# A change to a kernel

A Trainium2 kernel in Tile for eight cores. Each change is traced through the code before it is run; then its result is given, and at the end why.

## The inputs

From the reference program:

~~~python
kernel_name = 'mk_macaron_d1_jaxref_r8_86ccf9'
~~~

The reference program's inputs, by name, type and shape, before any split over the cores:

~~~text
L0_attn_hidden_states: bfloat16 [8, 256, 256]
L0_attn_Wq: bfloat16 [256, 256]
L0_attn_Wk: bfloat16 [256, 64]
L0_attn_Wv: bfloat16 [256, 64]
L0_attn_Wo: bfloat16 [256, 256]
L0_ffn_W_fc: bfloat16 [1024, 256]
L0_ffn_W_proj: bfloat16 [256, 1024]
~~~

## The kernel

This version passes the check below.

~~~python
import numpy as np
from contextlib import ExitStack
import ml_dtypes
from concourse import bass, mybir
from concourse.masks import make_identity
BF = mybir.dt.bfloat16
F32 = mybir.dt.float32
ALU = mybir.AluOpType
ACTF = mybir.ActivationFunctionType
AX = mybir.AxisListType.X
ALL8 = ("core_a", "core_b", "hbm")
GROUPS = [list(range(8))]
EPS32 = float(np.finfo(np.float32).eps)
def input_shard_spec():
    return {
        "L0_attn_hidden_states": (ALL8, None, None),
        "L0_ffn_W_fc": (ALL8, None),
        "L0_ffn_W_proj": (None, ALL8),
    }
def rope_tables():
    freq = 1.0 / 10000.0 ** (np.arange(0, 8, 2, dtype=np.float32) / 8)
    ang = np.arange(256, dtype=np.float32)[None, :] * freq[:, None]
    cos, sin = np.cos(ang), np.sin(ang)
    tab = np.zeros((4, 32, 3, 256), np.float32)
    for e in range(8):
        c, s = cos[e // 2], sin[e // 2] * (1 if e % 2 else -1)
        tab[:, e, 0], tab[:, 16 + e, 0] = c, c
        tab[:, e, 1], tab[:, 16 + e, 1] = s, s
        tab[:, e, 2], tab[:, 16 + e, 2] = c, s
    tab[:, 8:16, 0] = 1.0
    tab[:, 8:16, 2] = 1.0
    return tab.reshape(128, 768).astype(ml_dtypes.bfloat16)
def kernel(tc, ins, outs):
    nc = tc.nc
    V, S, P, T = nc.vector, nc.scalar, nc.gpsimd, nc.tensor
    E = mybir.EngineType
    x_d, out = ins["L0_attn_hidden_states"], outs[0]
    table = nc.inline_tensor(rope_tables(), name="rope")
    with ExitStack() as es:
        one = es.enter_context(tc.sbuf_pool(name="one", bufs=1))
        psum = es.enter_context(tc.psum_pool(name="psum", bufs=2))
        def ps(tag, shape, dt=F32):
            return psum.tile(shape, dt, name=tag, tag=tag, bufs=dict(sc=4, mm=2, y=2)[tag])
        def sb(shape, dt, name):
            return one.tile(shape, dt, name=name)
        wfc = sb([128, 256], BF, "wfc")
        wpj = sb([128, 2, 128], BF, "wpj")
        x_in = sb([128, 2, 256], BF, "x_in")
        wq = sb([128, 2, 256], BF, "wq")
        wk = sb([128, 2, 64], BF, "wk")
        wv = sb([128, 2, 64], BF, "wv")
        wo = sb([128, 2, 256], BF, "wo")
        tab = sb([128, 3, 256], BF, "tab")
        cp = lambda ap: ap.rearrange("(c p) n -> p c n", p=128)
        nc.sync.dma_start(out=wfc[:], in_=ins["L0_ffn_W_fc"][:, :])
        nc.scalar.dma_start(out=wpj[:], in_=cp(ins["L0_ffn_W_proj"]))
        nc.sync.dma_start(out=x_in[:], in_=cp(x_d[0]))
        nc.sync.dma_start(out=wq[:], in_=cp(ins["L0_attn_Wq"]))
        nc.sync.dma_start(out=wk[:], in_=cp(ins["L0_attn_Wk"]))
        for c in range(2):
            nc.sync.dma_start(out=wo[:, c, :], in_=ins["L0_attn_Wo"].rearrange("(b c e) n -> c b e n", c=2, e=16)[c])
        nc.sync.dma_start(out=tab[:], in_=table[:, :].rearrange("p (k s) -> p k s", k=3))
        nc.sync.dma_start(out=wv[:], in_=cp(ins["L0_attn_Wv"]))
        es.enter_context(tc.manual_schedule(engines={E.PE, E.DVE, E.Activation, E.Pool}))
        S.preload_act_table_set("natural_log_exp_and_others")
        zero = sb([128, 512], BF, "zero")
        V.memset(zero[:], 0.0)
        cst = sb([128, 3], F32, "cst")
        V.memset(cst[:, 0:1], 4.0 * EPS32)
        V.memset(cst[:, 1:2], 1e-5)
        V.memset(cst[:, 2:3], -0.5)
        eps5 = cst[:, 1:2]
        def keep_warm(n):
            for _ in range(n):
                T.matmul(heat[:], lhsT=zero[:, 0:128], rhs=zero[:], start=True, stop=True)
        ident = sb([128, 128], BF, "ident")
        make_identity(nc, ident[:])
        ones = sb([128, 128], BF, "ones")
        mean1 = sb([128, 128], BF, "mean1")
        nsq = sb([128, 128], BF, "nsq")
        V.memset(ones[:], 1.0)
        V.memset(mean1[:], 1.0 / 256)
        V.memset(nsq[:], -1.0 / 128)
        wqx = sb([128, 2, 4, 4, 32], BF, "wqx")
        wkx = sb([128, 2, 2, 4, 32], BF, "wkx")
        wvc = sb([128, 2, 64], BF, "wvc")
        vaug = sb([128, 2, 4, 17], BF, "vaug")
        P.memset(wqx[:], 0.0)
        P.memset(wkx[:], 0.0)
        P.memset(vaug[:], 1.0)
        kz = sb([128, 4, 2, 128], BF, "kz")
        P.memset(kz[:], 0.0)
        ev1 = sb([128, 8, 2, 128], BF, "ev1")
        ev2 = sb([128, 8, 256], BF, "ev2")
        w1l = sb([128, 2, 128], BF, "w1l")
        w2l = sb([128, 256], BF, "w2l")
        def mm(shape, dt=F32):
            return ps("mm", shape, dt)
        def transpose2(dst, src, eng, w=128):
            tp = mm([128, 2, w], BF)
            for c in range(2):
                T.transpose(tp[:, c, :], src(c), ident[0:w, 0:w])
            (S.copy if eng is S else V.tensor_copy)(dst, tp[:])
        class Tern:
            def __init__(self, w3, name):
                self.w3 = w3
                self.sg, self.ab, self.sw, self.m = (sb([128, 64, 4], BF, f"{n}_{name}") for n in ("sg", "ab", "sw", "m"))
                self.q = sb([128, 256], BF, f"q_{name}")
                self.count = 64
                self.tot = sb([128, 4], F32, f"tot_{name}")
                self.sc = sb([128, 4], BF, f"sc_{name}")
                self.scb = self.sc[:].unsqueeze(1).to_broadcast([128, 64, 4])
            def act(self):
                S.activation(self.sg[:].rearrange("p e g -> p g e"), self.w3, ACTF.Sign)
                S.activation(self.ab[:].rearrange("p e g -> p g e"), self.w3, ACTF.Abs, scale=2.0)
            def total(self):
                V.tensor_reduce(self.tot[:], self.w3, axis=AX, op=ALU.add, apply_absolute_value=True)
            def act_sum(self):
                S.activation(self.sg[:].rearrange("p e g -> p g e"), self.w3, ACTF.Sign)
                for g in range(4):
                    S.activation(self.ab[:, :, g], self.w3[:, g, :], ACTF.Abs, scale=2.0, accum_out=self.tot[:, g:g + 1])
                self.count = 128
            def scale(self):
                V.tensor_scalar(self.sc[:], self.tot[:], 1.0 / self.count, 1e-8, op0=ALU.mult, op1=ALU.max)
            def signed(self):
                V.tensor_tensor(self.sw[:], self.sg[:], self.scb, op=ALU.mult)
            def mask(self):
                V.tensor_tensor(self.m[:], self.ab[:], self.scb, op=ALU.is_gt)
            def final(self, c):
                gs = slice(2 * c, 2 * c + 2)
                V.tensor_tensor(self.part(c).rearrange("p (g e) -> p e g", g=2), self.m[:, :, gs], self.sw[:, :, gs], op=ALU.mult)
            def part(self, c):
                return self.q[:, c * 128:(c + 1) * 128]
        fc = Tern(wfc[:].rearrange("p (g e) -> p g e", g=4), "fc")
        pj = Tern(wpj[:].rearrange("p c (g e) -> p (c g) e", g=2), "pj")
        xcT = sb([128, 2, 2, 128], BF, "xcT")
        xc = sb([128, 2, 256], BF, "xc")
        dg = sb([128, 2, 128], BF, "dg")
        class Ln1:
            def __init__(self, ck):
                self.ck = ck
                self.st, self.mv = sb([128, 6], F32, f"st_{ck}"), sb([128, 2], F32, f"mv_{ck}")
            def stats(self):
                V.bn_stats(self.st[:], x_in[:, self.ck, :])
            def aggr(self):
                V.bn_aggr(self.mv[:], self.st[:])
            def center(self):
                V.tensor_scalar(xc[:, self.ck, :], x_in[:, self.ck, :], self.mv[:, 0:1], None, op0=ALU.subtract)
            def floor(self):
                ve, c4 = sb([128, 1], F32, f"ve_{self.ck}"), sb([128, 1], F32, f"c4_{self.ck}")
                P.tensor_scalar(ve[:], self.mv[:, 1:2], 1e-5, None, op0=ALU.add)
                P.tensor_tensor(c4[:], ve[:], ve[:], op=ALU.mult)
                P.tensor_scalar(dg[:, self.ck, :], ident[:], c4[:], 1024 * EPS32, op0=ALU.mult, op1=ALU.mult)
            def transp(self, eng):
                transpose2(xcT[:, self.ck, :, :], lambda c: xc[:, self.ck, c * 128:(c + 1) * 128], eng)
        ln = [Ln1(0), Ln1(1)]
        cm = sb([128, 384], BF, "cm")
        def col_means():
            cps = mm([128, 384])
            for w_, o_, n_ in ((wq, 0, 256), (wk, 256, 64), (wv, 320, 64)):
                for c in range(2):
                    T.matmul(cps[:, o_:o_ + n_], lhsT=mean1[:], rhs=w_[:, c, :], start=c == 0, stop=c == 1)
            S.copy(cm[:], cps[:])
        cmq = cm[:, 0:256].rearrange("p (g j e) -> p j g e", g=4, j=4)
        cmk = cm[:, 256:320].rearrange("p (g e) -> p g e", g=4)
        def less(eng, dst, src, m):
            eng.tensor_tensor(dst, src, m, op=ALU.subtract)
        def prep_k():
            for c in range(2):
                srk = wk[:, c, :].rearrange("p (g e) -> p g e", g=4)
                dst = wkx[:, :, c, :, :]
                less(P, dst[:, 0, :, 0:16], srk, cmk)
                less(P, dst[:, 0, :, 16:24], srk[:, :, 0:8], cmk[:, :, 0:8])
                for par in range(2):
                    twice = lambda ap: ap[:, :, 1 - par:8:2].unsqueeze(2).to_broadcast([128, 4, 2, 4])
                    less(P, dst[:, 1, :, :].rearrange("p g (k e) -> p g k e", k=2)[:, :, :, par:8:2], twice(srk), twice(cmk))
        def prep_q(c):
            src = wq[:, c, :].rearrange("p (g j e) -> p j g e", g=4, j=4)
            less(V, wqx[:, c, :, :, 0:16], src, cmq)
            for par in range(2):
                less(P, wqx[:, c, :, :, 16 + par:24:2], src[:, :, :, 1 - par:8:2], cmq[:, :, :, 1 - par:8:2])
        def prep_v(c):
            less(V, wvc[:, c, :], wv[:, c, :], cm[:, 320:384])
        woc = sb([128, 2, 256], BF, "woc")
        wos = sb([128, 2], F32, "wos")
        def prep_o():
            V.tensor_reduce(wos[:], wo[:], axis=AX, op=ALU.add)
            V.tensor_scalar(wos[:], wos[:], 1.0 / 256, None, op0=ALU.mult)
            for c in range(2):
                V.tensor_scalar(woc[:, c, :], wo[:, c, :], wos[:, c:c + 1], None, op0=ALU.subtract)
        class Ffn:
            def __init__(self, xT, w, name):
                self.xT, self.w, self.name = xT, w, name
                self.r1, self.h, self.hh = (sb([128, 8, w], BF, f"{n}_{name}") for n in ("r1", "h", "hh"))
                self.z = {}
                self.x2q = sb([128, 2, w], BF, f"x2q_{name}")
            def cols(self, k):
                return slice(0, self.w) if k is None else slice(64 * k, 64 * k + 64)
            def up(self, half, tag="mm", k=None):
                cs = self.cols(k)
                z = self.z[half, k] = ps(tag, [128, 4, cs.stop - cs.start])
                for r in range(4):
                    for c in range(2):
                        T.matmul(z[:, r, :], lhsT=ev1[:, 4 * half + r, c, :], rhs=self.xT[:, c, cs], start=c == 0, stop=c == 1)
            def relu(self, half, eng, k=None):
                dst, src = self.r1[:, 4 * half:4 * half + 4, self.cols(k)], self.z[half, k][:]
                if eng is S:
                    S.activation(dst, src, ACTF.Relu)
                else:
                    V.tensor_scalar(dst, src, 0.0, None, op0=ALU.max)
            def times_self(self, eng, dst, src, half, k):
                at = (slice(None), slice(4 * half, 4 * half + 4), self.cols(k))
                if eng is S:
                    S.activation(dst[at], src[at], ACTF.Square)
                else:
                    eng.tensor_tensor(dst[at], src[at], src[at], op=ALU.mult)
            def square(self, half, eng=None, k=None):
                self.times_self(eng or V, self.h, self.r1, half, k)
            def square2(self, half, eng=None, k=None):
                self.times_self(eng or V, self.hh, self.h, half, k)
            def down_t(self, half):
                if half == 0:
                    self.y = ps("y", [128, 2, self.w])
                    T.matmul(self.y[:], lhsT=zero[:, 0:128], rhs=zero[:, 0:2 * self.w], start=True, stop=False)
                for r in range(4 * half, 4 * half + 4):
                    for d in range(2):
                        T.matmul(self.y[:, d, :], lhsT=ev2[:, r, d * 128:(d + 1) * 128], rhs=self.h[:, r, :],
                                 start=False, stop=r == 7 and d == 1)
            def power_t(self, half, ck):
                if half == 0:
                    self.ms = ps("sc", [128, self.w])
                    T.matmul(self.ms[:], lhsT=ones[:], rhs=dg[:, ck, :], start=True, stop=False)
                for r in range(4 * half, 4 * half + 4):
                    T.matmul(self.ms[:], lhsT=ones[:], rhs=self.hh[:, r, :], start=False, stop=r == 7)
            def squares(self, k=None, eng=P):
                cs = self.cols(k)
                eng.tensor_tensor(self.x2q[:, :, cs], self.xT[:, :, cs], self.xT[:, :, cs], op=ALU.mult)
            def variance(self):
                self.vg = ps("sc", [self.w, 2])
                for c in range(2):
                    T.matmul(self.vg[:, 1:2], lhsT=self.x2q[:, c, :], rhs=mean1[:, 0:1], start=c == 0, stop=c == 1)
            def power(self, half):
                for r in range(4 * half, 4 * half + 4):
                    T.matmul(self.vg[:, 0:1], lhsT=self.hh[:, r, :], rhs=ones[:, 0:1], start=r == 0, stop=r == 7)
            def down(self, half, tag="y"):
                if half == 0:
                    self.y = ps(tag, [self.w, 256])
                for r in range(4 * half, 4 * half + 4):
                    T.matmul(self.y[:], lhsT=self.h[:, r, :], rhs=ev2[:, r, :], start=r == 0, stop=r == 7)
            def floor(self):
                ve, self.c4 = sb([self.w, 1], F32, f"ve_{self.name}"), sb([self.w, 1], F32, f"c4_{self.name}")
                V.tensor_scalar(ve[:], self.vg[:, 1:2], 1e-5, None, op0=ALU.add)
                V.scalar_tensor_tensor(self.c4[:], ve[:], 4.0 * EPS32, ve[:], op0=ALU.mult, op1=ALU.mult)
            def factor(self):
                l, self.f = (sb([self.w, 1], F32, f"{n}_{self.name}") for n in ("fl", "f"))
                S.activation(l[:], self.vg[:, 0:1], ACTF.Ln, scale=4.0 / 1024, bias=self.c4[:])
                S.activation(self.f[:], l[:], ACTF.Exp, scale=-0.5)
            def add(self, dst, res):
                V.scalar_tensor_tensor(dst, self.y[:], self.f[:], res, op0=ALU.mult, op1=ALU.add)
        u1 = sb([128, 2, 2, 128], BF, "u1")
        x1T = sb([128, 2, 2, 128], BF, "x1T")
        xnT = sb([128, 2, 2, 128], BF, "xnT")
        x1c = sb([128, 2, 2, 128], BF, "x1c")
        qsb = sb([128, 4, 256], BF, "qsb")
        f1 = [Ffn(xcT[:, ck, :, :], 128, f"1{ck}") for ck in range(2)]
        rows = {}
        def row_ln(key, src, **kw):
            l = rows[key] = sb([128, 128], F32, f"rl_{key}")
            S.activation(l[:], src, ACTF.Ln, **kw)
        def row_exp(key):
            f = sb([128, 128], F32, f"rf_{key}")
            S.activation(f[:], rows[key][:], ACTF.Exp, scale=-0.5)
            rows[key] = f[:].unsqueeze(1).to_broadcast([128, 2, 128])
        def f_ln(ck):
            row_ln(f"f{ck}", f1[ck].ms[:], scale=4.0 / 1024)
        def f_exp(ck):
            row_exp(f"f{ck}")
        def half_ffn(ck):
            V.tensor_tensor(u1[:, ck, :, :], f1[ck].y[:], rows[f"f{ck}"], op=ALU.mult)
        def residual(ck):
            V.tensor_tensor(x1T[:, ck, :, :], u1[:, ck, :, :], xcT[:, ck, :, :], op=ALU.add)
        sq, m2 = (sb([128, 2, 2, 128], BF, "sq"), sb([128, 2, 128], BF, "m2"))
        mps, e2 = [None, None], [None, None]
        def mean(ck, tag):
            mps[ck] = ps(tag, [128, 128])
            for c in range(2):
                T.matmul(mps[ck][:], lhsT=mean1[:], rhs=u1[:, ck, c, :], start=c == 0, stop=c == 1)
        def sq_x(ck, eng):
            if eng is S:
                S.activation(sq[:, ck, :, :], x1T[:, ck, :, :], ACTF.Square)
            else:
                V.tensor_tensor(sq[:, ck, :, :], x1T[:, ck, :, :], x1T[:, ck, :, :], op=ALU.mult)
        def sq_mean(ck):
            S.activation(m2[:, ck, :], mps[ck][:], ACTF.Square)
        def var(ck, tag):
            e2[ck] = ps(tag, [128, 128])
            for c in range(2):
                T.matmul(e2[ck][:], lhsT=mean1[:], rhs=sq[:, ck, c, :], start=c == 0, stop=False)
            T.matmul(e2[ck][:], lhsT=nsq[:], rhs=m2[:, ck, :], start=False, stop=True)
        def n_ln(ck):
            row_ln(f"n{ck}", e2[ck][:], bias=eps5)
        def n_exp(ck):
            row_exp(f"n{ck}")
        def center_x(ck):
            V.tensor_tensor(x1c[:, ck, :, :], x1T[:, ck, :, :], mps[ck][:].unsqueeze(1).to_broadcast([128, 2, 128]), op=ALU.subtract)
        def norm_x(ck):
            P.tensor_tensor(xnT[:, ck, :, :], x1T[:, ck, :, :], rows[f"n{ck}"], op=ALU.mult)
        tabn = sb([128, 2, 3, 128], F32, "tabn")
        def table_k(ck):
            V.tensor_tensor(tabn[:, ck, 0:2, :], tab[:, 0:2, ck * 128:(ck + 1) * 128], rows[f"n{ck}"], op=ALU.mult)
        def table_q(ck):
            P.tensor_tensor(tabn[:, ck, 2, :], tab[:, 2, ck * 128:(ck + 1) * 128], rows[f"n{ck}"][:, 0, :], op=ALU.mult)
        x1t = sb([128, 2, 256], BF, "x1t")
        def residual_t(ck):
            xt = ps("y", [128, 256])
            T.matmul(xt[:], lhsT=ident[:], rhs=x_in[:, ck, :], start=True, stop=False)
            for c in range(2):
                T.matmul(xt[:, c * 128:(c + 1) * 128], lhsT=u1[:, ck, c, :], rhs=ident[:], start=False, stop=c == 1)
            S.copy(x1t[:, ck, :], xt[:])
        kps, qps, vps = [None, None], [None, None], [None, None]
        def proj_k(ck, tag):
            kps[ck] = ps(tag, [128, 2, 128])
            for ab in range(2):
                for c in range(2):
                    T.matmul(kps[ck][:, ab, :], lhsT=wkx[:, ab, c, :, :], rhs=x1T[:, ck, c, :], start=c == 0, stop=c == 1)
        def proj_q(ck, n, *tags):
            qps[ck] = []
            for j0 in range(0, 4, n):
                t = ps(tags[j0 // n], [128, n, 128])
                for j in range(n):
                    for c in range(2):
                        T.matmul(t[:, j, :], lhsT=wqx[:, c, j0 + j, :, :], rhs=x1T[:, ck, c, :], start=c == 0, stop=c == 1)
                qps[ck].append(t)
        def proj_v(ck, tag, eng):
            vps[ck] = ps(tag, [128, 64])
            for c in range(2):
                T.matmul(vps[ck][:], lhsT=xnT[:, ck, c, :], rhs=wvc[:, c, :], start=c == 0, stop=c == 1)
            (S.copy if eng is S else V.tensor_copy)(vaug[:, ck, :, 0:16], vps[ck][:].rearrange("p (g e) -> p g e", g=4))
        ktmp = sb([128, 2, 2, 128], BF, "ktmp")
        def rope_k(ck):
            V.tensor_tensor(ktmp[:, ck, :, :], kps[ck][:], tabn[:, ck, 0:2, :], op=ALU.mult)
        def add_k(ck, g, eng):
            row = slice(32 * g, 32 * g + 32)
            eng.tensor_tensor(kz[row, g, ck, :], ktmp[row, ck, 0, :], ktmp[row, ck, 1, :], op=ALU.add)
        def rope_q(ck, k):
            n = 4 // len(qps[ck])
            V.tensor_tensor(qsb[:, n * k:n * k + n, ck * 128:(ck + 1) * 128], qps[ck][k][:], tabn[:, ck, 2:3, :].to_broadcast([128, n, 128]), op=ALU.mult)
        CH = [(0, 128), (128, 64), (192, 64)]
        pt = [sb([128, 2, 4, 4, w], BF, f"pt_{i}") for i, (_, w) in enumerate(CH)]
        def score(i, g, t0=0):
            s0, w = CH[i]
            n = 128 // w
            t = ps("sc", [128, n, 4, w])
            for k in range(n):
                T.matmul(t[:, k, :, :], lhsT=kz[:, g, t0 + k, :], rhs=qsb[:, :, s0:s0 + w], start=True, stop=True)
            S.activation(pt[i][:, t0:t0 + n, g, :, :], t[:], ACTF.Exp, scale=0.25)
        o = [None] * 3
        onT2, x2T2, x2, every, fin = ([sb(shape, dt, f"{n}_{f}") for f in range(2)] for n, shape, dt in (
            ("onT", [128, 2, 128], BF), ("x2T", [128, 2, 128], BF), ("x2", [128, 256], F32), ("every", [128, 8, 256], BF), ("fin", [128, 256], BF)))
        half_of = lambda t, i: t[s0_f(i)][:, :, CH[i][0] % 128:CH[i][0] % 128 + CH[i][1]]
        s0_f = lambda i: CH[i][0] // 128
        onT, x2T = [half_of(onT2, i) for i in range(3)], [half_of(x2T2, i) for i in range(3)]
        f2 = [Ffn(x2T2[f][:], 128, f"2{f}") for f in range(2)]
        def pv(i, g):
            w = CH[i][1]
            if g == 0:
                o[i] = ps("y", [128, w // 8, 17])
            for b in range(2):
                for c in range(w // 64):
                    for tch in range(2):
                        lhsT = pt[i][:, tch, g, 2 * b + c, :] if w == 128 else pt[i][:, tch, g, 2 * b:2 * b + 2, :].rearrange("p c s -> p (c s)")
                        T.matmul(o[i][:, 8 * c + 2 * g + b, :], lhsT=lhsT, rhs=vaug[:, tch, g, :], start=tch == 0, stop=tch == 1)
        def inv_o(i):
            rec = sb([128, CH[i][1] // 8], F32, f"rec_{i}")
            V.reciprocal(rec[:], o[i][:, :, 16])
            return rec
        def norm_o(i, rec):
            n = CH[i][1] // 8
            on = sb([128, n, 16], BF, f"on_{i}")
            V.tensor_tensor(on[:], o[i][:, :, 0:16], rec[:].unsqueeze(2).to_broadcast([128, n, 16]), op=ALU.mult)
            return on[:].rearrange("p h e -> p (h e)")
        def turn_o(i, onf):
            if CH[i][1] == 128:
                transpose2(onT[i], lambda c: onf[:, c * 128:(c + 1) * 128], V)
            else:
                tp = mm([128, 128], BF)
                T.transpose(tp[:], onf, ident[:])
                V.tensor_copy(onT[i], tp[:].rearrange("p (c s) -> p c s", c=2))
        def proj_t(i):
            s0, w = CH[i]
            xp = mm([128, 2, w])
            for d in range(2):
                for c in range(2):
                    T.matmul(xp[:, d, :], lhsT=woc[:, c, d * 128:(d + 1) * 128], rhs=onT[i][:, c, :], start=c == 0, stop=c == 1)
            V.tensor_tensor(x2T[i], xp[:], x1c[:, s0 // 128, :, s0 % 128:s0 % 128 + w], op=ALU.add)
        def proj(f):
            y2 = ps("y", [128, 256])
            T.matmul(y2[:], lhsT=ident[:], rhs=x1t[:, f, :], start=True, stop=False)
            for c in range(2):
                T.matmul(y2[:], lhsT=onT2[f][:, c, :], rhs=wo[:, c, :], start=False, stop=c == 1)
            S.copy(x2[f][:], y2[:])
        cnt, flag = sb([128, 3], BF, "cnt"), sb([1, 1], mybir.dt.int32, "flag")
        def inside(i, rec):
            n = CH[i][1] // 8
            low, ok = sb([128, n], F32, f"low_{i}"), sb([128, n], F32, f"ok_{i}")
            V.tensor_scalar(low[:], rec[:], 1e-25, None, op0=ALU.is_gt)
            V.scalar_tensor_tensor(ok[:], rec[:], 1e25, low[:], op0=ALU.is_lt, op1=ALU.mult, accum_out=cnt[:, i:i + 1])
        def count():
            tot = ps("mm", [1, 1])
            for i in range(3):
                T.matmul(tot[:], lhsT=cnt[:, i:i + 1], rhs=ones[:, 0:1], start=i == 0, stop=i == 2)
            return tot
        def raise_flag(tot):
            V.tensor_scalar(flag[:], tot[:], 128.0 * 32 - 0.5, None, op0=ALU.is_lt)
        def exact():
            with tc.For_i(0, 4, 1) as g:
                one_g = bass.ds(g, 1)
                for ck in range(2):
                    oe = ps("y", [128, 4, 17])
                    for b in range(2):
                        sc = ps("sc", [128, 2, 256])
                        for c in range(2):
                            T.matmul(sc[:, c, :], lhsT=qsb[:, 2 * b + c, ck * 128:(ck + 1) * 128], rhs=kz[:, one_g, :, :].rearrange("p g t s -> p (g t s)"), start=True, stop=True)
                        top, pe, pT = ex_m[b], ex_p[b], ex_t[b]
                        V.tensor_reduce(top[:], sc[:], axis=AX, op=ALU.max)
                        V.tensor_scalar(top[:], top[:], -0.25, None, op0=ALU.mult)
                        tp = mm([128, 2, 2, 128], BF)
                        for c in range(2):
                            S.activation(pe[:, c, :], sc[:, c, :], ACTF.Exp, scale=0.25, bias=top[:, c:c + 1])
                            for t in range(2):
                                T.transpose(tp[:, c, t, :], pe[:, c, t * 128:(t + 1) * 128], ident[:])
                        V.tensor_copy(pT[:], tp[:])
                        for c in range(2):
                            for t in range(2):
                                T.matmul(oe[:, 2 * c + b, :], lhsT=pT[:, c, t, :], rhs=vaug[:, t, one_g, :].rearrange("p g e -> p (g e)"), start=t == 0, stop=t == 1)
                    V.reciprocal(ex_r[:], oe[:, :, 16])
                    V.tensor_tensor(ex_o[:, ck, :, one_g, :, :].rearrange("p c g b e -> p c (g b) e"), oe[:, :, 0:16].rearrange("p (c b) e -> p c b e", c=2),
                                    ex_r[:].rearrange("p (c b) -> p c b", c=2).unsqueeze(3).to_broadcast([128, 2, 2, 16]), op=ALU.mult)
            for ck in range(2):
                transpose2(onT2[ck][:], lambda c: ex_o[:, ck, c, :, :, :].rearrange("p g b e -> p (g b e)"), V)
        ex_m, ex_r = [sb([128, 2], F32, f"ex_m{b}") for b in range(2)], sb([128, 4], F32, "ex_r")
        ex_o = sb([128, 2, 2, 4, 2, 16], BF, "ex_o")
        ex_p = [sb([128, 2, 256], BF, f"ex_p{b}") for b in range(2)]
        ex_t = [sb([128, 2, 2, 128], BF, f"ex_t{b}") for b in range(2)]
        with tc.collective(replica_groups=GROUPS, shared_outs=[ev1[:], ev2[:]], sems=2) as cc:
            a, b = cc.sems
            heat = ps("y", [128, 512])
            keep_warm(7)
            fc.act()
            fc.total()
            fc.scale()
            fc.signed()
            fc.mask()
            for c in range(2):
                fc.final(c)
            pj.act_sum()
            for c in range(2):
                tp = mm([128, 128], BF)
                T.transpose(tp[:], fc.part(c), ident[:])
                (S.copy, V.tensor_copy)[c](w1l[:, c, :], tp[:])
                if c == 0:
                    ln[0].stats()
            n1 = cc.remote_dma_broadcast_einops(ev1[:], w1l[:], remote_sem=a, repeat="R p c f -> S p R c f")
            pj.scale()
            ln[0].aggr()
            pj.signed()
            pj.mask()
            ln[0].center()
            for c in range(2):
                pj.final(c)
            keep_warm(2)
            col_means()
            ln[0].transp(S)
            ln[1].stats()
            transpose2(w2l[:].rearrange("p (c d) -> p c d", c=2), pj.part, S)
            ln[1].aggr()
            ln[1].center()
            n2 = cc.remote_dma_broadcast_einops(ev2[:], w2l[:], remote_sem=b, repeat="R p f -> S p R f")
            ln[0].floor()
            ln[1].transp(S)
            ln[1].floor()
            cc.wait_inc(a, n1, acquire=[ev1[:]])
            cc.wait_inc(b, n2, acquire=[ev2[:]])
        prep_k()
        for c in range(2):
            prep_q(c)
            prep_v(c)
        prep_o()
        for ck in range(2):
            for half in range(2):
                f1[ck].up(half, "sc")
        for ck in range(2):
            for half in range(2):
                f1[ck].relu(half, S)
        f1[0].square(0)
        f1[0].square(1)
        f1[0].square2(0)
        f1[0].square2(1)
        f1[0].down_t(0)
        f1[0].down_t(1)
        f1[0].power_t(0, 0)
        f1[0].power_t(1, 0)
        f_ln(0)
        f_exp(0)
        f1[1].square(0)
        f1[1].square(1)
        f1[1].square2(0)
        f1[1].square2(1)
        f1[1].down_t(0)
        f1[1].down_t(1)
        half_ffn(0)
        residual(0)
        sq_x(0, V)
        f1[1].power_t(0, 1)
        mean(0, "mm")
        sq_mean(0)
        f1[1].power_t(1, 1)
        var(0, "mm")
        proj_k(0, "sc")
        proj_q(0, 4, "sc")
        center_x(0)
        f_ln(1)
        f_exp(1)
        n_ln(0)
        n_exp(0)
        residual_t(0)
        half_ffn(1)
        residual(1)
        table_k(0)
        table_q(0)
        mean(1, "mm")
        sq_x(1, S)
        sq_mean(1)
        rope_k(0)
        residual_t(1)
        rope_q(0, 0)
        var(1, "mm")
        add_k(0, 0, V)
        add_k(0, 1, V)
        add_k(0, 2, P)
        add_k(0, 3, P)
        norm_x(0)
        proj_k(1, "y")
        proj_q(1, 4, "y")
        n_ln(1)
        n_exp(1)
        table_k(1)
        table_q(1)
        rope_k(1)
        rope_q(1, 0)
        add_k(1, 0, V)
        add_k(1, 1, V)
        add_k(1, 2, P)
        add_k(1, 3, P)
        center_x(1)
        norm_x(1)
        for g in range(4):
            score(0, g, 0)
        proj_v(0, "mm", V)
        for g in range(4):
            score(0, g, 1)
        proj_v(1, "mm", V)
        score(1, 0)
        pv(0, 0)
        pv(0, 1)
        score(1, 1)
        pv(0, 2)
        score(1, 2)
        pv(0, 3)
        rec0 = inv_o(0)
        onf0 = norm_o(0, rec0)
        inside(0, rec0)
        score(1, 3)
        score(2, 0)
        turn_o(0, onf0)
        pv(1, 0)
        pv(1, 1)
        score(2, 1)
        proj_t(0)
        f2[0].squares()
        pv(1, 2)
        score(2, 2)
        pv(1, 3)
        rec1 = inv_o(1)
        onf1 = norm_o(1, rec1)
        score(2, 3)
        f2[0].up(0, "sc")
        turn_o(1, onf1)
        f2[0].relu(0, V)
        f2[0].up(1, "sc")
        proj_t(1)
        f2[1].squares(0)
        for g in range(4):
            pv(2, g)
        f2[0].relu(1, S)
        rec2 = inv_o(2)
        f2[1].up(0, "sc", 0)
        f2[1].up(1, "sc", 0)
        onf2 = norm_o(2, rec2)
        inside(1, rec1)
        inside(2, rec2)
        f2[1].relu(0, S, 0)
        f2[1].relu(1, S, 0)
        turn_o(2, onf2)
        f2[0].square(0)
        tot = count()
        f2[0].square2(0, S)
        raise_flag(tot)
        f2[0].square(1)
        f2[0].square2(1, S)
        redo = nc.values_load(flag[:], engines=[E.PE, E.DVE, E.Activation, E.Pool, E.SP], min_val=0, max_val=1,
                              skip_runtime_bounds_check_because="a comparison writes 0 or 1")
        with tc.If(redo > 0):
            exact()
            for i in range(2):
                proj_t(i)
            f2[0].squares()
            f2[1].squares(0)
            for f, k in ((0, None), (1, 0)):
                for half in range(2):
                    f2[f].up(half, "sc", k)
                    f2[f].relu(half, S, k)
            for half in range(2):
                f2[0].square(half)
                f2[0].square2(half)
        proj_t(2)
        f2[1].squares(1, V)
        f2[0].down(0)
        f2[0].variance()
        f2[0].power(0)
        f2[0].power(1)
        f2[0].floor()
        f2[0].factor()
        f2[1].up(0, "sc", 1)
        f2[1].relu(0, S, 1)
        f2[0].down(1)
        f2[1].up(1, "sc", 1)
        f2[1].relu(1, S, 1)
        proj(0)
        f2[1].square(0)
        f2[1].square2(0, S)
        f2[0].add(fin[0][:], x2[0][:])
        f2[1].square(1)
        f2[1].square2(1, S)
        def send(cc, i):
            return cc.remote_dma_broadcast_einops(every[i][:], fin[i][:], remote_sem=cc.sems[i], repeat="R p f -> S p R f")
        with tc.collective(replica_groups=GROUPS, shared_outs=[e[:] for e in every], sems=2) as cc:
            ns = [send(cc, 0)]
            f2[1].down(0, "sc")
            f2[1].variance()
            f2[1].power(0)
            proj(1)
            f2[1].power(1)
            f2[1].floor()
            f2[1].factor()
            f2[1].down(1)
            f2[1].add(fin[1][:], x2[1][:])
            ns.append(send(cc, 1))
            for i in range(2):
                cc.wait_inc(cc.sems[i], ns[i], acquire=[every[i][:]])
        for i in range(2):
            nc.sync.dma_start(out=out[:, i * 128:i * 128 + 128, :].rearrange("r p d -> p r d"), in_=every[i][:])
~~~

## The check

Each version is built for the chip and then run in the instruction-level simulator with its race detector on. The run must end, and the outputs must be finite and agree with the reference within bounds. A version can fail by a data race, a semaphore race, a deadlock, NaN or inf, wrong values, a read of memory that it has not written, or a refusal by the build. The simulator fills memory that was never written with NaN and refuses most reads of bytes that still belong to an earlier tile. Tile gives a tile its slot at its first write; tiles of one tag take their slots in the order in which the code first writes them, while other ready work may be reordered; a deadlock over slots is found when the kernel is built. The race detector takes semaphore waits and drains, with what follows from them, as order. Queue order serves between TensorE's matmuls and transposes, except in the row-tile case below; on another engine it does not order a compute instruction's write after an earlier compute instruction's read, whatever the distance. It also counts as data races, when nothing orders them, two engines on one PSUM bank and 32-partition quadrant, reads included; two matmuls from different row tiles of one tiling mode into one bank and quadrant; and two Pool instructions in which different Q7 cores both read or both write the same 16 partitions, the cores being counted from each operand's start partition. A wait on an engine's compute instruction covers its earlier compute instructions. Most reads of SBUF or PSUM bytes last written under another tensor's name are refused, padding included.

## Change 1, to the kernel above

~~~diff
--- before.py
+++ after.py
@@ -193,6 +193,7 @@
                 self.xT, self.w, self.name = xT, w, name
                 self.r1, self.h, self.hh = (sb([128, 8, w], BF, f"{n}_{name}") for n in ("r1", "h", "hh"))
                 self.z = {}
+                self.y = None
                 self.x2q = sb([128, 2, w], BF, f"x2q_{name}")
             def cols(self, k):
                 return slice(0, self.w) if k is None else slice(64 * k, 64 * k + 64)
@@ -243,7 +244,7 @@
                 for r in range(4 * half, 4 * half + 4):
                     T.matmul(self.vg[:, 0:1], lhsT=self.hh[:, r, :], rhs=ones[:, 0:1], start=r == 0, stop=r == 7)
             def down(self, half, tag="y"):
-                if half == 0:
+                if self.y is None:
                     self.y = ps(tag, [self.w, 256])
                 for r in range(4 * half, 4 * half + 4):
                     T.matmul(self.y[:], lhsT=self.h[:, r, :], rhs=ev2[:, r, :], start=r == 0, stop=r == 7)
@@ -355,8 +356,9 @@
                 T.matmul(t[:, k, :, :], lhsT=kz[:, g, t0 + k, :], rhs=qsb[:, :, s0:s0 + w], start=True, stop=True)
             S.activation(pt[i][:, t0:t0 + n, g, :, :], t[:], ACTF.Exp, scale=0.25)
         o = [None] * 3
-        onT2, x2T2, x2, every, fin = ([sb(shape, dt, f"{n}_{f}") for f in range(2)] for n, shape, dt in (
-            ("onT", [128, 2, 128], BF), ("x2T", [128, 2, 128], BF), ("x2", [128, 256], F32), ("every", [128, 8, 256], BF), ("fin", [128, 256], BF)))
+        every = [sb([128, 8, 256], BF, "every_0")] + [sb([64, 8, 256], BF, f"every_{i}") for i in (1, 2)]
+        onT2, x2T2, x2, fin = ([sb(shape, dt, f"{n}_{f}") for f in range(2)] for n, shape, dt in (
+            ("onT", [128, 2, 128], BF), ("x2T", [128, 2, 128], BF), ("x2", [128, 256], F32), ("fin", [128, 256], BF)))
         half_of = lambda t, i: t[s0_f(i)][:, :, CH[i][0] % 128:CH[i][0] % 128 + CH[i][1]]
         s0_f = lambda i: CH[i][0] // 128
         onT, x2T = [half_of(onT2, i) for i in range(3)], [half_of(x2T2, i) for i in range(3)]
@@ -393,30 +395,33 @@
                 for c in range(2):
                     T.matmul(xp[:, d, :], lhsT=woc[:, c, d * 128:(d + 1) * 128], rhs=onT[i][:, c, :], start=c == 0, stop=c == 1)
             V.tensor_tensor(x2T[i], xp[:], x1c[:, s0 // 128, :, s0 % 128:s0 % 128 + w], op=ALU.add)
-        def proj(f):
-            y2 = ps("y", [128, 256])
+        def proj(f, tag="y"):
+            y2 = ps(tag, [128, 256])
             T.matmul(y2[:], lhsT=ident[:], rhs=x1t[:, f, :], start=True, stop=False)
             for c in range(2):
                 T.matmul(y2[:], lhsT=onT2[f][:, c, :], rhs=wo[:, c, :], start=False, stop=c == 1)
             S.copy(x2[f][:], y2[:])
-        cnt, flag = sb([128, 3], BF, "cnt"), sb([1, 1], mybir.dt.int32, "flag")
+        good = sb([128, 2, 32], BF, "good")
+        bad, flag = sb([1, 64], BF, "bad"), sb([1, 1], F32, "flag")
         def inside(i, rec):
             n = CH[i][1] // 8
-            low, ok = sb([128, n], F32, f"low_{i}"), sb([128, n], F32, f"ok_{i}")
-            V.tensor_scalar(low[:], rec[:], 1e-25, None, op0=ALU.is_gt)
-            V.scalar_tensor_tensor(ok[:], rec[:], 1e25, low[:], op0=ALU.is_lt, op1=ALU.mult, accum_out=cnt[:, i:i + 1])
+            cs = slice((0, 16, 24)[i], (0, 16, 24)[i] + n)
+            P.tensor_scalar(good[:, 0, cs], rec[:], 1e-25, None, op0=ALU.is_gt)
+            P.tensor_scalar(good[:, 1, cs], rec[:], 1e25, None, op0=ALU.is_lt)
         def count():
-            tot = ps("mm", [1, 1])
-            for i in range(3):
-                T.matmul(tot[:], lhsT=cnt[:, i:i + 1], rhs=ones[:, 0:1], start=i == 0, stop=i == 2)
+            tot = ps("mm", [1, 64])
+            T.matmul(tot[:], lhsT=ones[:, 0:1], rhs=good[:].rearrange("p a n -> p (a n)"), start=True, stop=True)
             return tot
         def raise_flag(tot):
-            V.tensor_scalar(flag[:], tot[:], 128.0 * 32 - 0.5, None, op0=ALU.is_lt)
+            V.tensor_scalar(bad[:], tot[:], 127.5, None, op0=ALU.is_lt, op1=ALU.add, accum_out=flag[:])
+        def load_flag():
+            return nc.values_load(flag[:].bitcast(mybir.dt.int32), engines=[E.PE, E.DVE, E.Activation, E.Pool, E.SP], min_val=0, max_val=2 ** 31 - 1,
+                                  skip_runtime_bounds_check_because="a count, as the bits of a float that is not negative")
         def exact():
             with tc.For_i(0, 4, 1) as g:
                 one_g = bass.ds(g, 1)
+                oes = ps("y", [128, 2, 4, 17])
                 for ck in range(2):
-                    oe = ps("y", [128, 4, 17])
                     for b in range(2):
                         sc = ps("sc", [128, 2, 256])
                         for c in range(2):
@@ -432,9 +437,9 @@
                         V.tensor_copy(pT[:], tp[:])
                         for c in range(2):
                             for t in range(2):
-                                T.matmul(oe[:, 2 * c + b, :], lhsT=pT[:, c, t, :], rhs=vaug[:, t, one_g, :].rearrange("p g e -> p (g e)"), start=t == 0, stop=t == 1)
-                    V.reciprocal(ex_r[:], oe[:, :, 16])
-                    V.tensor_tensor(ex_o[:, ck, :, one_g, :, :].rearrange("p c g b e -> p c (g b) e"), oe[:, :, 0:16].rearrange("p (c b) e -> p c b e", c=2),
+                                T.matmul(oes[:, ck, 2 * c + b, :], lhsT=pT[:, c, t, :], rhs=vaug[:, t, one_g, :].rearrange("p g e -> p (g e)"), start=t == 0, stop=t == 1)
+                    V.reciprocal(ex_r[:], oes[:, ck, :, 16])
+                    V.tensor_tensor(ex_o[:, ck, :, one_g, :, :].rearrange("p c g b e -> p c (g b) e"), oes[:, ck, :, 0:16].rearrange("p (c b) e -> p c b e", c=2),
                                     ex_r[:].rearrange("p (c b) -> p c b", c=2).unsqueeze(3).to_broadcast([128, 2, 2, 16]), op=ALU.mult)
             for ck in range(2):
                 transpose2(onT2[ck][:], lambda c: ex_o[:, ck, c, :, :, :].rearrange("p g b e -> p (g b e)"), V)
@@ -587,32 +592,33 @@
         f2[0].up(0, "sc")
         turn_o(1, onf1)
         f2[0].relu(0, V)
-        f2[0].up(1, "sc")
+        for g in range(4):
+            pv(2, g)
         proj_t(1)
         f2[1].squares(0)
-        for g in range(4):
-            pv(2, g)
+        rec2 = inv_o(2)
+        f2[0].up(1, "sc")
         f2[0].relu(1, S)
-        rec2 = inv_o(2)
-        f2[1].up(0, "sc", 0)
-        f2[1].up(1, "sc", 0)
         onf2 = norm_o(2, rec2)
         inside(1, rec1)
         inside(2, rec2)
+        f2[1].up(0, "sc", 0)
         f2[1].relu(0, S, 0)
+        f2[0].square(0)
+        turn_o(2, onf2)
+        f2[1].up(1, "sc", 0)
         f2[1].relu(1, S, 0)
-        turn_o(2, onf2)
-        f2[0].square(0)
+        f2[0].square2(0)
         tot = count()
-        f2[0].square2(0, S)
+        f2[0].square(1)
+        f2[0].down(0)
+        proj_t(2)
         raise_flag(tot)
-        f2[0].square(1)
         f2[0].square2(1, S)
-        redo = nc.values_load(flag[:], engines=[E.PE, E.DVE, E.Activation, E.Pool, E.SP], min_val=0, max_val=1,
-                              skip_runtime_bounds_check_because="a comparison writes 0 or 1")
+        redo = load_flag()
         with tc.If(redo > 0):
             exact()
-            for i in range(2):
+            for i in range(3):
                 proj_t(i)
             f2[0].squares()
             f2[1].squares(0)
@@ -623,40 +629,46 @@
             for half in range(2):
                 f2[0].square(half)
                 f2[0].square2(half)
-        proj_t(2)
-        f2[1].squares(1, V)
-        f2[0].down(0)
+            f2[0].down(0)
+        f2[1].squares(1)
+        f2[0].down(1)
+        f2[1].square(0, V, 0)
+        f2[1].square(1, V, 0)
+        f2[1].square2(0, P, 0)
+        f2[1].square2(1, P, 0)
+        f2[1].up(0, "sc", 1)
+        f2[1].relu(0, S, 1)
         f2[0].variance()
         f2[0].power(0)
         f2[0].power(1)
         f2[0].floor()
         f2[0].factor()
-        f2[1].up(0, "sc", 1)
-        f2[1].relu(0, S, 1)
-        f2[0].down(1)
         f2[1].up(1, "sc", 1)
         f2[1].relu(1, S, 1)
+        f2[1].square(0, V, 1)
         proj(0)
-        f2[1].square(0)
-        f2[1].square2(0, S)
         f2[0].add(fin[0][:], x2[0][:])
-        f2[1].square(1)
-        f2[1].square2(1, S)
+        f2[1].square2(0, S, 1)
+        f2[1].square(1, V, 1)
+        f2[1].square2(1, S, 1)
+        pieces = [(0, 0, 128), (1, 0, 64), (1, 64, 64)]
         def send(cc, i):
-            return cc.remote_dma_broadcast_einops(every[i][:], fin[i][:], remote_sem=cc.sems[i], repeat="R p f -> S p R f")
-        with tc.collective(replica_groups=GROUPS, shared_outs=[e[:] for e in every], sems=2) as cc:
+            f, p0, n = pieces[i]
+            return cc.remote_dma_broadcast_einops(every[i][:], fin[f][p0:p0 + n, :], remote_sem=cc.sems[i], repeat="R p f -> S p R f")
+        with tc.collective(replica_groups=GROUPS, shared_outs=[e[:] for e in every], sems=3) as cc:
             ns = [send(cc, 0)]
+            proj(1, "mm")
             f2[1].down(0, "sc")
             f2[1].variance()
             f2[1].power(0)
-            proj(1)
             f2[1].power(1)
             f2[1].floor()
             f2[1].factor()
             f2[1].down(1)
             f2[1].add(fin[1][:], x2[1][:])
-            ns.append(send(cc, 1))
-            for i in range(2):
+            for i in (1, 2):
+                ns.append(send(cc, i))
+            for i in range(3):
                 cc.wait_inc(cc.sems[i], ns[i], acquire=[every[i][:]])
-        for i in range(2):
-            nc.sync.dma_start(out=out[:, i * 128:i * 128 + 128, :].rearrange("r p d -> p r d"), in_=every[i][:])
+        for i, (f, p0, n) in enumerate(pieces):
+            nc.sync.dma_start(out=out[:, f * 128 + p0:f * 128 + p0 + n, :].rearrange("r p d -> p r d"), in_=every[i][:])
~~~

### Trace

1. The diff, in order:
 - `Ffn.__init__` gains `self.y = None`, and `down` allocates when `self.y is None` instead of at half 0.
 - `every` becomes three tiles: `[128, 8, 256]` and two `[64, 8, 256]`.
 - `proj` takes a tag.
 - `cnt` gives way to `good` `[128, 2, 32]`; `bad` and an F32 `flag` are added.
 - `inside` moves to Pool, `count` becomes one matmul into `[1, 64]`, and `raise_flag` sums through `accum_out`; `load_flag` reads the float's bits.
 - `exact` uses one PSUM tile `oes` per trip.
 - The tail is reordered: `pv(2, g)` moves earlier; `down(0)` and `proj_t(2)` go before the `If`, with copies inside it.
 - `f2[1]` squares in 64-column halves.
 - The last collective has three pieces and three semaphores.

2. `self.y is None`: `f1` uses `down_t`, which assigns `self.y` itself. For `f2[0]`, `down(0)` before the `If` allocates tag `y`. The call inside the `If` keeps that tile, and `down(1)` adds to it. Does the repeat double the sum? Its r=0 matmul has `start=True`, which by the Trainium skill's PSUM page clears the written-bits and overwrites; r=1..3 then add. On a chip both paths leave r=0..3, and `down(1)` adds r=4..7 with `stop` at 7. No other group uses that bank meanwhile, because the tile is live until `add`.

3. Tag `y`, two slots: `o[0]`, `o[1]`, `o[2]`, `f2[0].y`, `oes`, `proj(0)`. `o[2]` needs `o[0]`, whose last reader `norm_o(0, rec0)` is earlier in the code. `f2[0].y` needs `o[1]`, last read in `norm_o(1, rec1)`, also earlier. `oes` needs `o[2]`, last read in `norm_o(2, rec2)`, before the `If`. The old `exact` took two `oe` tiles per trip, and with `f2[0].y` held only one slot is free. The new code takes one tile per trip: trip 0 takes it, and trips 1 to 3 reuse it after the reads of `oes[:, 1]`. `proj(0)` takes that slot afterwards. `proj(1, "mm")` needs no `y`. No cycle appears.

4. Tag `mm`, two slots: `turn_o(2)`, `tot`, `xp` of `proj_t(2)`. `xp` needs the `turn_o(2)` tile, copied by Vector earlier. `tot` is still live, since `raise_flag` comes after `proj_t(2)`, but it holds the other slot. Vector's order is the transpose copy, `square2(0)`, `square(1)`, the `x2T` addition, then `raise_flag`; each waits only on earlier work. Inside the `If` both slots are free. This closes.

5. Tag `sc`, four slots: each `up` tile is freed by its `relu`, now mostly straight after it. `f2[0].up(0)` is freed by the Vector `relu` before `up(1)`. After the `If`: `up(0, "sc", 1)`, `vg`, `up(1, "sc", 1)`, then `f2[1].y` and its `vg`. Every tile four places back has all its readers earlier in the code.

6. `oes` puts both `ck` halves in one bank: 2·4·17 fp32 is 544 bytes of 2,048. While Vector reads `oes[:, 0]`, PE may reach `oes[:, 1]`. Is that a bank conflict? Tile orders any two engines on one bank of one tensor. A `start=True` for `ck=1` clears bits, not data, and each t pair is consecutive, so the `ck=0` values survive.

7. `good`: which columns are written? `inside(0)` covers 0:16, `inside(1)` 16:24, `inside(2)` 24:32, each in both planes. That makes 64 columns, all before `count()` reads them. All Pool operands of `inside` are SBUF and start at partition 0, so in it the Q7 cores keep their own partitions. A value of 1 is exact in BF. The matmul gives 128 per column when all pass, and 127.5 separates that from a failure. The old product of two tests equals requiring both columns to pass.

8. `raise_flag`: the input is PSUM, `bad` is BF in SBUF, and `accum_out=flag[:]` is F32. `op1=ALU.add` with a `None` second scalar reads as the reduction operator; the builder's rule is not printed, and the Trainium skill does not say. The sum is a count from 0 to 64 held in fp32, so no low-precision accumulation. Zero has bits 0; any positive count has positive int32 bits within `2 ** 31 - 1`. On a chip a spurious nonzero would only take the exact path.

9. The `If` body: now that `proj_t(2)` runs before it, is `x2T[2]` stale after `exact()`? `range(3)` rewrites it. `f2[0].h`, `hh`, `x2q` and the first half of `y` are redone. For `f2[1]`, r1 columns 0:64 are redone; its square, columns 64:128 and `squares(1)` come after the `If`. Nothing computed earlier from old `onT2` survives.

10. `f2[1].h`: `square` covers halves 0 and 1 for k=0 and k=1. `hh`: Pool does k=0 and Scalar k=1, both halves. `x2q`: `squares(0)` and `squares(1)` cover both column halves. All precede `power`, `down` and `variance`. Pool reads only SBUF.

11. `f2[0]` order: `up(1)` follows `pv(2, g)`; `relu(1, S)` precedes `square(1)`, which precedes `square2(1, S)`. `down(0)` needs only h rows 0..3, from `square(0)`. `variance` and `power` use two columns of one `vg` bank in sequence; the later `start` clears bits only, so the variance data stays.

12. Sends: piece 2 takes `fin[1][64:128, :]` into `every[2]` partitions 0..63. Shapes agree at 64 × 256 per sender, and a DMA may change partitions. Each piece has its own semaphore, count `ns[i]` and acquire, so no other piece's increments can meet its wait. `fin[1]` is written wholly by `add` before both sends. The output rows are 0:128, 128:192 and 192:256, covering 256. SBUF grows by about 4 KiB for `every`, plus small tiles. Whether the collective limits semaphores to two, or wants 128-partition outputs, is not shown.

13. Weighing: slots and columns close. The riskiest new access is `f2[0].y`, held across the `If` and rewritten inside; on a chip `start=r == 0` closes the rewrite, and the single `oes` tile closes the slots. What remains are builder details: the `accum_out` form and the three-piece broadcast. A pass is forecast.

Verdict before the run: it passes the check (chance of passing: 80 in 100).

### Result

The version passed the check.

## Why change 1 passed

A near version deadlocked:

~~~text
concourse.bass_interp.DeadlockException: Deadlock detected!
Tile y_773 (needed by I-761, BassTileLoopBlock from kernel.py::421) is waiting for a slot of tag 'y' (without tag= or offset=, a tile's tag is its name) of pool 'psum' (bufs=2); only 1 of that tag's slots is held (by y_740), but this control-flow block can't start until as many are free as its body uses.
If the tiles on a line above must be live at the same time, raise bufs= for their tag or give some of them another tag.
Core 0 deadlocked waiting for tile slot y_773 (space=PSUM, bytes=262144, tag=Some("y_psum_98")) in instruction I-761
[cut]
~~~

From that version to this one:

~~~diff
--- before.py
+++ after.py
@@ -421,6 +421,6 @@
             with tc.For_i(0, 4, 1) as g:
                 one_g = bass.ds(g, 1)
+                oes = ps("y", [128, 2, 4, 17])
                 for ck in range(2):
-                    oe = ps("y", [128, 4, 17])
                     for b in range(2):
                         sc = ps("sc", [128, 2, 256])
@@ -438,7 +438,7 @@
                         for c in range(2):
                             for t in range(2):
-                                T.matmul(oe[:, 2 * c + b, :], lhsT=pT[:, c, t, :], rhs=vaug[:, t, one_g, :].rearrange("p g e -> p (g e)"), start=t == 0, stop=t == 1)
-                    V.reciprocal(ex_r[:], oe[:, :, 16])
-                    V.tensor_tensor(ex_o[:, ck, :, one_g, :, :].rearrange("p c g b e -> p c (g b) e"), oe[:, :, 0:16].rearrange("p (c b) e -> p c b e", c=2),
+                                T.matmul(oes[:, ck, 2 * c + b, :], lhsT=pT[:, c, t, :], rhs=vaug[:, t, one_g, :].rearrange("p g e -> p (g e)"), start=t == 0, stop=t == 1)
+                    V.reciprocal(ex_r[:], oes[:, ck, :, 16])
+                    V.tensor_tensor(ex_o[:, ck, :, one_g, :, :].rearrange("p c g b e -> p c (g b) e"), oes[:, ck, :, 0:16].rearrange("p (c b) e -> p c b e", c=2),
                                     ex_r[:].rearrange("p (c b) -> p c b", c=2).unsqueeze(3).to_broadcast([128, 2, 2, 16]), op=ALU.mult)
             for ck in range(2):
~~~

The place that could most easily break is tag `y` (two slots) at the `If`. Change 1 moves `f2[0].down(0)` in front of the branch, so `f2[0].y` holds one slot across it; `f2[0].down(1)` and `add` still need that tile afterwards.

The near version's message states the rule: the loop block "can't start until as many are free as its body uses". There one slot was held (by `y_740`, likely `f2[0].y`), and the body wrote `oe = ps("y", [128, 4, 17])` once per `ck`, so it used two slots. With `bufs=2` only one could be free, and the holder is released only after the block: a cycle found at build.

This version allocates `oes = ps("y", [128, 2, 4, 17])` once per trip, outside the `ck` loop, so the body uses one slot, and one is free once `norm_o(2, rec2)` has read `o[2]`. The two `ck` results lie side by side in 2·4·17·4 = 544 bytes, inside one 2 KiB bank. Each accumulation pair (t = 0, 1) is consecutive, and by the PSUM page `start` clears bits, not data, so the `ck=0` sums survive. In the passing kernel before the change, `down(0)` came after the `If`, so no `f2` output tile held a `y` slot there and two could be free.

On a chip. No chip run of this version is shown, and a pass in the simulator leaves that open.

The trace in hindsight. Step 3 decided it: it counted one slot left beside `f2[0].y` and one `oes` per trip, against two `oe` before. It argued through reuse order; the message's rule is stricter, as the loop block here, whose body uses only `oes` of tag `y`, needs that one slot free at the start, and one is. The result settles step 8's doubt over `accum_out` with `op1=ALU.add` and step 12's over three semaphores and 64-partition shared outputs: the build accepts them. Both steps rested on builder rules not printed. The pass alone does not show that the redo arm's values were exercised.

To carry over. When a change keeps a pool tile live across an `If` that contains a loop block, count the slots of that tag which the loop block's body uses beside the kept tile's and check that this many can be free before the block starts.
